# Last MLP layer and y store moved from a one-partition row to a [128, 2] column layout

A Trainium2 kernel in raw Bass, reviewed for correctness before it was run.

## The reference

~~~python
import numpy as np
import jax
import jax.numpy as jnp
def _softmax(x, axis=-1):
    return jax.nn.softmax(x, axis=axis)
def _gelu(x):
    return jax.nn.gelu(x, approximate=True)
def _silu(x):
    return jax.nn.silu(x)
def _sigmoid(x):
    return jax.nn.sigmoid(x)
def _layernorm(x, axis=-1, eps=1e-05):
    m = jnp.mean(x, axis=axis, keepdims=True)
    v = jnp.var(x, axis=axis, keepdims=True)
    return (x - m) / jnp.sqrt(v + eps)
def _scatter_add(tgt, idx, src, axis=0):
    return tgt.at[idx].add(src)
def _segment_sum(src, seg, n):
    return jax.ops.segment_sum(src, seg, n)
kernel_name = 'mk_dlrm_tower_d1_rec_r8_927fab'
def setup_inputs(seed: int=0):
    np.random.seed(seed)
    _w = jnp.asarray
    def _rec_inputs():
        import jax
        import jax.numpy as jnp
        _tk = jax.random.key(seed)
        ids = jnp.stack([jax.random.randint(jax.random.fold_in(_tk, 200 + f), (2048,), 0, v, jnp.int32) for f, v in enumerate([1250, 125000, 1250, 1250, 1250, 1000, 1250, 1000, 12500, 1000, 1250, 1000, 1250, 1000, 1250, 12500, 12500, 12500, 12500, 12500, 1000, 1250, 12500, 1250, 1250, 1000])], axis=1)
        tbl_0 = 0.05 * jax.random.normal(jax.random.fold_in(_tk, 500 + 0), (1250, 128), jnp.float32)
        tbl_1 = 0.05 * jax.random.normal(jax.random.fold_in(_tk, 500 + 1), (125000, 128), jnp.float32)
        tbl_2 = 0.05 * jax.random.normal(jax.random.fold_in(_tk, 500 + 2), (1250, 128), jnp.float32)
        tbl_3 = 0.05 * jax.random.normal(jax.random.fold_in(_tk, 500 + 3), (1250, 128), jnp.float32)
        tbl_4 = 0.05 * jax.random.normal(jax.random.fold_in(_tk, 500 + 4), (1250, 128), jnp.float32)
        tbl_5 = 0.05 * jax.random.normal(jax.random.fold_in(_tk, 500 + 5), (1000, 128), jnp.float32)
        tbl_6 = 0.05 * jax.random.normal(jax.random.fold_in(_tk, 500 + 6), (1250, 128), jnp.float32)
        tbl_7 = 0.05 * jax.random.normal(jax.random.fold_in(_tk, 500 + 7), (1000, 128), jnp.float32)
        tbl_8 = 0.05 * jax.random.normal(jax.random.fold_in(_tk, 500 + 8), (12500, 128), jnp.float32)
        tbl_9 = 0.05 * jax.random.normal(jax.random.fold_in(_tk, 500 + 9), (1000, 128), jnp.float32)
        tbl_10 = 0.05 * jax.random.normal(jax.random.fold_in(_tk, 500 + 10), (1250, 128), jnp.float32)
        tbl_11 = 0.05 * jax.random.normal(jax.random.fold_in(_tk, 500 + 11), (1000, 128), jnp.float32)
        tbl_12 = 0.05 * jax.random.normal(jax.random.fold_in(_tk, 500 + 12), (1250, 128), jnp.float32)
        tbl_13 = 0.05 * jax.random.normal(jax.random.fold_in(_tk, 500 + 13), (1000, 128), jnp.float32)
        tbl_14 = 0.05 * jax.random.normal(jax.random.fold_in(_tk, 500 + 14), (1250, 128), jnp.float32)
        tbl_15 = 0.05 * jax.random.normal(jax.random.fold_in(_tk, 500 + 15), (12500, 128), jnp.float32)
        tbl_16 = 0.05 * jax.random.normal(jax.random.fold_in(_tk, 500 + 16), (12500, 128), jnp.float32)
        tbl_17 = 0.05 * jax.random.normal(jax.random.fold_in(_tk, 500 + 17), (12500, 128), jnp.float32)
        tbl_18 = 0.05 * jax.random.normal(jax.random.fold_in(_tk, 500 + 18), (12500, 128), jnp.float32)
        tbl_19 = 0.05 * jax.random.normal(jax.random.fold_in(_tk, 500 + 19), (12500, 128), jnp.float32)
        tbl_20 = 0.05 * jax.random.normal(jax.random.fold_in(_tk, 500 + 20), (1000, 128), jnp.float32)
        tbl_21 = 0.05 * jax.random.normal(jax.random.fold_in(_tk, 500 + 21), (1250, 128), jnp.float32)
        tbl_22 = 0.05 * jax.random.normal(jax.random.fold_in(_tk, 500 + 22), (12500, 128), jnp.float32)
        tbl_23 = 0.05 * jax.random.normal(jax.random.fold_in(_tk, 500 + 23), (1250, 128), jnp.float32)
        tbl_24 = 0.05 * jax.random.normal(jax.random.fold_in(_tk, 500 + 24), (1250, 128), jnp.float32)
        tbl_25 = 0.05 * jax.random.normal(jax.random.fold_in(_tk, 500 + 25), (1000, 128), jnp.float32)
        _rk = jax.random.fold_in(_tk, 7)
        r_dense_features = -0.000520686 + 1.00062 * jax.random.normal(jax.random.fold_in(_rk, 101), (2048, 128), jnp.float32)
        W_top1 = 0.0405887 * jax.random.normal(jax.random.fold_in(_tk, 801), (607, 512), jnp.float32)
        W_top2 = 0.0441942 * jax.random.normal(jax.random.fold_in(_tk, 802), (512, 256), jnp.float32)
        W_top3 = 0.0625 * jax.random.normal(jax.random.fold_in(_tk, 803), (256, 1), jnp.float32)
        b_top1 = jnp.zeros((512,), jnp.float32)
        b_top2 = jnp.zeros((256,), jnp.float32)
        return (r_dense_features, ids, tbl_0, tbl_1, tbl_2, tbl_3, tbl_4, tbl_5, tbl_6, tbl_7, tbl_8, tbl_9, tbl_10, tbl_11, tbl_12, tbl_13, tbl_14, tbl_15, tbl_16, tbl_17, tbl_18, tbl_19, tbl_20, tbl_21, tbl_22, tbl_23, tbl_24, tbl_25, W_top1, b_top1, W_top2, b_top2, W_top3)
    r_dense_features, ids, tbl_0, tbl_1, tbl_2, tbl_3, tbl_4, tbl_5, tbl_6, tbl_7, tbl_8, tbl_9, tbl_10, tbl_11, tbl_12, tbl_13, tbl_14, tbl_15, tbl_16, tbl_17, tbl_18, tbl_19, tbl_20, tbl_21, tbl_22, tbl_23, tbl_24, tbl_25, W_top1, b_top1, W_top2, b_top2, W_top3 = _rec_inputs()
    def _L0_rec_setup():
        import jax, jax.numpy as jnp
        import numpy as np
        F = 26
        N = F + 1
        _TRIU_I, _TRIU_J = np.triu_indices(N, k=1)
        key = jax.random.key(seed)
        k1, k2 = jax.random.split(key)
        B, D = (2048, 128)
        dense_features = jax.random.normal(k1, (B, D), dtype=jnp.float32)
        sparse_features = jax.random.normal(k2, (B, F, D), dtype=jnp.float32)
        return {'dense_features': dense_features, 'sparse_features': sparse_features}
    _L0_rec_all = _L0_rec_setup()
    _L0_rec_in = {k: v for k, v in _L0_rec_all.items() if k in ()}
    del _L0_rec_all
    return {'r_dense_features': r_dense_features, 'ids': ids, 'tbl_0': tbl_0, 'tbl_1': tbl_1, 'tbl_2': tbl_2, 'tbl_3': tbl_3, 'tbl_4': tbl_4, 'tbl_5': tbl_5, 'tbl_6': tbl_6, 'tbl_7': tbl_7, 'tbl_8': tbl_8, 'tbl_9': tbl_9, 'tbl_10': tbl_10, 'tbl_11': tbl_11, 'tbl_12': tbl_12, 'tbl_13': tbl_13, 'tbl_14': tbl_14, 'tbl_15': tbl_15, 'tbl_16': tbl_16, 'tbl_17': tbl_17, 'tbl_18': tbl_18, 'tbl_19': tbl_19, 'tbl_20': tbl_20, 'tbl_21': tbl_21, 'tbl_22': tbl_22, 'tbl_23': tbl_23, 'tbl_24': tbl_24, 'tbl_25': tbl_25, 'W_top1': W_top1, 'b_top1': b_top1, 'W_top2': W_top2, 'b_top2': b_top2, 'W_top3': W_top3}
def reference(r_dense_features, ids, tbl_0, tbl_1, tbl_2, tbl_3, tbl_4, tbl_5, tbl_6, tbl_7, tbl_8, tbl_9, tbl_10, tbl_11, tbl_12, tbl_13, tbl_14, tbl_15, tbl_16, tbl_17, tbl_18, tbl_19, tbl_20, tbl_21, tbl_22, tbl_23, tbl_24, tbl_25, W_top1, b_top1, W_top2, b_top2, W_top3):
    import jax
    import jax.numpy as jnp
    def _L0_rec_ref(dense_features, sparse_features):
        import jax, jax.numpy as jnp
        import numpy as np
        F = 26
        N = F + 1
        _TRIU_I, _TRIU_J = np.triu_indices(N, k=1)
        combined = jnp.concatenate([dense_features[:, None, :], sparse_features], axis=1)
        interactions = jnp.einsum('bnd,bmd->bnm', combined, combined)
        interactions_flat = interactions[:, _TRIU_I, _TRIU_J]
        return jnp.concatenate([dense_features, interactions_flat], axis=1)
    e = jnp.stack([tbl_0[ids[:, 0]], tbl_1[ids[:, 1]], tbl_2[ids[:, 2]], tbl_3[ids[:, 3]], tbl_4[ids[:, 4]], tbl_5[ids[:, 5]], tbl_6[ids[:, 6]], tbl_7[ids[:, 7]], tbl_8[ids[:, 8]], tbl_9[ids[:, 9]], tbl_10[ids[:, 10]], tbl_11[ids[:, 11]], tbl_12[ids[:, 12]], tbl_13[ids[:, 13]], tbl_14[ids[:, 14]], tbl_15[ids[:, 15]], tbl_16[ids[:, 16]], tbl_17[ids[:, 17]], tbl_18[ids[:, 18]], tbl_19[ids[:, 19]], tbl_20[ids[:, 20]], tbl_21[ids[:, 21]], tbl_22[ids[:, 22]], tbl_23[ids[:, 23]], tbl_24[ids[:, 24]], tbl_25[ids[:, 25]]], axis=1)
    z = _L0_rec_ref(r_dense_features, e)
    z = z.reshape(z.shape[0], -1)
    h = jnp.concatenate([z, r_dense_features], axis=1)
    h = jnp.maximum(h @ W_top1 + b_top1, 0.0)
    h = jnp.maximum(h @ W_top2 + b_top2, 0.0)
    y = h @ W_top3
    return y
_drawn_inputs = setup_inputs
def setup_inputs(seed=0):
    import zlib
    import numpy as np
    out = dict(_drawn_inputs(seed))
    spreads = {'b_top1': (0.0, 0.1), 'b_top2': (0.0, 0.1)}
    factors = {}
    for name, (base, spread) in spreads.items():
        noise = np.random.default_rng([zlib.crc32(name.encode()), seed]).standard_normal(out[name].shape)
        drawn = base * np.exp(spread * noise) if base else spread * noise
        out[name] = jnp.asarray(drawn.astype(out[name].dtype))
    for name, factor in factors.items():
        out[name] = (out[name] * factor).astype(out[name].dtype)
    return out
~~~

## The kernel before

This version passed the check below.

~~~python
from contextlib import ExitStack
import numpy as np
import concourse.bass as bass
from concourse import mybir
ALU = mybir.AluOpType
ACT = mybir.ActivationFunctionType
F32 = mybir.dt.float32
F32R = mybir.dt.float32r
I32 = mybir.dt.int32
B, D, TABLES = 2048, 128, 26
NODES = TABLES + 1
P = 128
TILE = 128
GROUP = 2 * TILE
TILES, GROUPS = B // TILE, B // GROUP
RING = 4
QUAD = 4
SLOT = P // QUAD
PAD = SLOT - NODES
BLOCK = 32
BLOCKS = GROUP // QUAD // BLOCK
NPAIRS = NODES * (NODES - 1) // 2
ZSPLIT = [0, 5, 11, 26]
ZSLICES = len(ZSPLIT) - 1
H1, H2 = 512, 256
ROWS = 125
SPRAY = 112
ONE_HOT = [5, 7, 9, 11, 13, 20, 25]
GATHERED = [f for f in range(TABLES) if f not in ONE_HOT]
NG, NO = len(GATHERED), len(ONE_HOT)
ORDER = [0] + [1 + f for f in GATHERED] + [1 + f for f in ONE_HOT]
TGROUPS = -(-NG // 4)
QBANKS = TILE // QUAD // 4
GRAM_SIDE = [0, 1, 0, 0]
MAXSLICE = 4
ONE_HOT_SLOTS = 7
ONE_HOT_BESIDE = [2, 3, 4, 6, 7, 8, 10]
def pair_start(n):
    return n * (2 * NODES - n - 1) // 2
ZROWS = [pair_start(b) - pair_start(a) for a, b in zip(ZSPLIT, ZSPLIT[1:])]
ZAT = [sum(ZROWS[:c]) + sum(PAD + n + 1 for n in ZSPLIT[:c + 1]) for c in range(ZSLICES)]
_last = [(n, 2) for n in reversed(range(ZSPLIT[2], ZSPLIT[3]))]
_rest = [(n, c) for pair in zip(reversed(range(ZSPLIT[0], ZSPLIT[1])), reversed(range(ZSPLIT[1] + 1, ZSPLIT[2])))
         for c, n in enumerate(pair)] + [(ZSPLIT[1], 1)]
TURN_ORDER = [x for i, last in enumerate(_last) for x in [last] + _rest[i:i + 1]]
STEPS = ([("pairs", c) for c in range(ZSLICES)] + [("layer1", m) for m in range(H1 // P)]
         + [("layer2", m) for m in range(H2 // P)] + [("layer3", 0)])
STEP_AT = {step: i for i, step in enumerate(STEPS)}
AFTER_UNIT = {2: STEPS[0:3], 3: STEPS[3:5], 4: STEPS[5:7], 5: STEPS[7:9], 6: STEPS[9:10]}
TURN_AFTER = {1: [0], 2: [1], 3: [2], 4: [3], 5: [4]}
TURN_AFTER_FIRST = {5: [0, 1, 2], 6: [3, 4]}
SPLIT_AFTER = {3: [0], 5: [1], 6: [2], 7: [3], 9: [4], 11: [5], 13: [6]}
ACT_TAILS = 2
SPLIT_AHEAD = 3
TURNED_BY = [1 + max(i for i, (_, c) in enumerate(TURN_ORDER) if c == slice_c) for slice_c in range(ZSLICES)]
def build(nc, dense_cols, ids_rows, ids_cols, tables, w1, w2, vectors, y):
    slices = [tables[f].shape[0] // ROWS for f in ONE_HOT]
    assert all(tables[f].shape[0] == ROWS * n for f, n in zip(ONE_HOT, slices))
    assert sorted(q for after in TURN_AFTER.values() for q in after) == list(range(TGROUPS))
    assert sum(ZROWS) == NPAIRS and max(ZROWS) <= P and len(STEPS) % 2 == 0 and len(TURN_ORDER) == NODES - 1
    with ExitStack() as ctx:
        def sb(name, shape, dt=F32):
            return ctx.enter_context(nc.sbuf_tensor(name, shape, dt))
        def bank(name):
            return ctx.enter_context(nc.psum_tensor(name, [P, 512], F32))
        def sem(name):
            return ctx.enter_context(nc.semaphore(name))
        ident = sb("ident", [P, P])
        row_number_i = sb("row_number_i", [P, 2, max(slices)], I32)
        row_number = sb("row_number", [P, 2, max(slices)])
        index = sb("index", [P, TILES * NG], I32)
        index_now = sb("index_now", [P, RING, NG], I32)
        w1d = sb("w1d", [P, H1])
        w1z = sb("w1z", [P, ZSLICES, H1])
        w2s = sb("w2s", [P, H1 // P, H2])
        columns = sb("columns", [P, (H1 + 2 * H2) // P])
        b1s, b2s, w3s = (columns[:, a // P:b // P] for a, b in ((0, H1), (H1, H1 + H2), (H1 + H2, H1 + 2 * H2)))
        part_hi = [sb(f"part_hi{u}", [ROWS, n, D], F32R) for u, n in enumerate(slices)]
        part_lo = [sb(f"part_lo{u}", [ROWS, n, D], F32R) for u, n in enumerate(slices)]
        carrier = sb("carrier", [P, 1], I32)
        warm = sb("warm", [P, 1])
        rows = sb("rows", [P, RING, NG, D])
        ids_all = sb("ids_all", [P, NO, GROUP], I32)
        one_hot = sb("one_hot", [ROWS, ONE_HOT_SLOTS, MAXSLICE, GROUP], F32R)
        features = sb("features", [P, GROUP, SLOT])
        dense_t = sb("dense_t", [P, 2, GROUP])
        y_row = sb("y_row", [1, GROUP])
        widths = [(NODES - 1) * (GROUP // QUAD), BLOCKS * (ZAT[-1] + ZROWS[-1]), ZSLICES * GROUP]
        work = sb("work", [P, sum(widths)])
        products, by_sample, by_pair = (work[:, sum(widths[:i]):sum(widths[:i + 1])] for i in range(3))
        h1 = products[:, 0:H1 // P * GROUP].rearrange("p (m s) -> p m s", s=GROUP)
        h2 = products[:, H1 // P * GROUP:(H1 + H2) // P * GROUP].rearrange("p (m s) -> p m s", s=GROUP)
        products = products.rearrange("p (n g) -> p n g", g=GROUP // QUAD)
        by_sample = by_sample.rearrange("p (b n) -> p b n", b=BLOCKS)
        by_pair = by_pair.rearrange("p (c s) -> p c s", s=GROUP)
        late_rows = [rows[:, slot, :, :].rearrange("p n d -> p (n d)") for slot in (2, 3)]
        at = [sum(slices[:u]) * D for u in range(4)]
        stage = [area[0:ROWS, a:a + n * D] for n, (area, a) in zip(slices, (
            (work, at[0]), (work, at[1]), (work, at[2]), (late_rows[0], 0), (late_rows[0], slices[3] * D),
            (late_rows[1], 0), (late_rows[1], slices[5] * D)))]
        assert at[3] <= sum(widths)
        rows_ps = [bank(f"rows_ps{i}") for i in range(2)]
        lookup_ps = [bank(f"lookup_ps{i}") for i in range(2)]
        gram_ps = [bank(f"gram_ps{i}") for i in range(2)]
        mlp_ps = [bank(f"mlp_ps{i}") for i in range(2)]
        gram_ring = gram_ps + mlp_ps
        last_layer1 = lookup_ps + mlp_ps
        last_pairs = rows_ps + gram_ps[0:1]
        last_layer2 = rows_ps
        last_layer3 = gram_ps[1]
        index_landed = sem("index_landed")
        raw_landed = [sem(f"raw_landed{u}") for u in range(NO)]
        zeroth_ids_landed, first_ids_landed = sem("zeroth_ids_landed"), sem("first_ids_landed")
        ids_landed = [sem(f"ids_landed{u}") for u in range(NO)]
        rows_landed = [sem(f"rows_landed{i}") for i in range(RING)]
        w1d_landed = sem("w1d_landed")
        dense_t_landed = [sem(f"dense_t_landed{i}") for i in range(2)]
        weights_landed = sem("weights_landed")
        y_stored = sem("y_stored")
        cleared = sem("cleared")
        ident_ready = sem("ident_ready")
        iota_ready = sem("iota_ready")
        index_ready = sem("index_ready")
        row_number_ready = sem("row_number_ready")
        padding_ready = sem("padding_ready")
        lo_ready = sem("lo_ready")
        w1d_ready = sem("w1d_ready")
        one_hot_ready = sem("one_hot_ready")
        products_turned = sem("products_turned")
        y_copied = sem("y_copied")
        hi_ready = sem("hi_ready")
        lookup_copied = sem("lookup_copied")
        dense_copied = sem("dense_copied")
        pairs_copied = sem("pairs_copied")
        h1_ready = sem("h1_ready")
        h2_ready = sem("h2_ready")
        rows_copied = sem("rows_copied")
        gram_copied = [sem("gram_copied_act"), sem("gram_copied_dve")]
        one_hot_used = sem("one_hot_used")
        rows_turned = sem("rows_turned")
        gram_done = sem("gram_done")
        step_done = {kind: sem(f"{kind}_done") for kind in ("pairs", "layer1", "layer2", "layer3")}
        per_group = {"pairs": ZSLICES, "layer1": H1 // P, "layer2": H2 // P, "layer3": 1}
        step_copied = {"pairs": pairs_copied, "layer1": h1_ready, "layer2": h2_ready,
                       "layer3": y_copied}
        granules = []
        for u, n in enumerate(slices):
            parts = 2 * -(-n // (2 * MAXSLICE))
            granules += [(u, part.tolist()) for part in np.array_split(np.arange(n), parts)]
        NGRAN = len(granules)
        used_by = [sum(v <= u for v, _ in granules) for u in range(NO)]
        assert NGRAN % ONE_HOT_SLOTS == 0 and len(ONE_HOT_BESIDE) == ONE_HOT_SLOTS
        def load_tail(engine, u):
            engine.dma_start(stage[u][SPRAY:ROWS, :], raw_table(u)[SPRAY:ROWS, :]).then_inc(raw_landed[u], 16)
        def raw_table(u):
            return tables[ONE_HOT[u]].rearrange("(p c) d -> p (c d)", p=ROWS)
        def gram_copies(side, r):
            return sum(GRAM_SIDE[n % 4] == side for n in range(r))
        def copy_products(engine, copy, side, group, s, r, first):
            if GRAM_SIDE[r % 4] != side:
                return
            engine.wait_ge(gram_done, (group * 2 + s) * QBANKS + (r + 1))
            if first and s == 0 and gram_copies(side, r) == 0:
                engine.wait_ge(lo_ready, NO)
            g = s * (TILE // QUAD) + 4 * r
            for j in range(QUAD):
                part = slice(j * SLOT, (j + 1) * SLOT)
                src = gram_ring[r % 4][part, 0:4 * QUAD * (NODES - 1)].rearrange("p (w i m) -> p i m w", w=4, i=QUAD)[:, j, :, :]
                ev = copy(products[part, :, g:g + 4], src)
            ev.then_inc(gram_copied[side], 1)
        def for_tiles(late, turn, multiply):
            for r in range(QBANKS):
                multiply(0, r)
                if r < TGROUPS and not late:
                    turn(1, r)
            if late:
                for q in range(TGROUPS):
                    turn(1, q)
            for r in range(QBANKS):
                multiply(1, r)
        def turned_after(u, early):
            return (TURN_AFTER_FIRST if early else TURN_AFTER).get(u, [])
        def group_1(turn, odd):
            return type(turn) is int and turn == 0 and odd == 1
        def early(turn, odd):
            return type(turn) is int and turn == 0
        def late(turn, odd, last):
            return early(turn, odd) or last
        block = ctx.enter_context(nc.Block())
        def over_groups(engine, body):
            body(0, 0, True, False)
            body(0, 1, False, False)
            with engine.Fori(1, GROUPS // 2 - 1) as turn:
                body(turn, 0, False, False)
                body(turn, 1, False, False)
            body(GROUPS // 2 - 1, 0, False, False)
            body(GROUPS // 2 - 1, 1, False, True)
        @block.sync
        def _(sp):
            def load_ids(group, u):
                sp.dma_start(ids_all[:, u, :], ids_rows[group, u, :].partition_broadcast(P)).then_inc(ids_landed[u], 16)
            def load_dense(group, odd):
                sp.dma_start(dense_t[:, odd, :], dense_cols[:, bass.ds(group * GROUP, GROUP)]).then_inc(dense_t_landed[odd], 16)
            def store_y(group):
                sp.wait_ge(y_copied, group + 1)
                sp.dma_start(y[bass.ds(group * GROUP, GROUP), :].rearrange("(a s) o -> a (s o)", a=1), y_row[:]
                             ).then_inc(y_stored, 16)
            sp.dma_start(index[:], ids_cols).then_inc(index_landed, 16)
            for u in range(NO):
                sp.dma_start(stage[u][0:SPRAY, :], raw_table(u)[0:SPRAY, :]).then_inc(raw_landed[u], 16)
                if u == 0:
                    sp.dma_start(ids_all[:, 1:NO, :].rearrange("p u s -> p (u s)"),
                                 ids_rows[0, 1:NO, :].rearrange("u s -> (u s)").partition_broadcast(P)
                                 ).then_inc(first_ids_landed, 16)
                if u >= ACT_TAILS:
                    load_tail(sp, u)
            sp.dma_start(w1d[:], w1[0:D, :]).then_inc(w1d_landed, 16)
            sp.dma_start(dense_t[:].rearrange("p i s -> p (i s)"), w1[D + NPAIRS:, :]).then_inc(w1d_landed, 16)
            for c in range(ZSLICES):
                at = D + sum(ZROWS[:c])
                sp.dma_start(w1z[0:ZROWS[c], c, :], w1[at:at + ZROWS[c], :]).then_inc(weights_landed, 16)
            sp.dma_start(w2s[:], w2.rearrange("(c p) n -> p c n", p=P)).then_inc(weights_landed, 16)
            sp.dma_start(columns[:], vectors).then_inc(weights_landed, 16)
            def body(turn, odd, first, last):
                group = turn * 2 + odd
                if first:
                    sp.wait_ge(w1d_ready, 1)
                    load_dense(0, 0)
                    load_dense(1, 1)
                if not last:
                    for u in range(NO):
                        sp.wait_ge(one_hot_ready, group * NGRAN + used_by[u])
                        load_ids(group + 1, u)
                if not first:
                    if not last:
                        sp.wait_ge(step_done["layer1"], group * (H1 // P))
                        load_dense(group + 1, 1 - odd)
                    store_y(group - 1)
            over_groups(sp, body)
            store_y(GROUPS - 1)
            sp.wait_ge(y_stored, GROUPS * 16)
        @block.gpsimd
        def _(pool):
            for kind, n in enumerate((min(slices), max(slices))):
                nc.gpsimd.iota(row_number_i[:, kind, 0:n], [[1, n]], base=0, channel_multiplier=n).then_inc(iota_ready, 1)
            nc.gpsimd.memset(ident[:], 0.0).then_inc(cleared, 1)
            pool.wait_ge(cleared, 1)
            nc.gpsimd.affine_select(out=ident[:], in_=ident[:], compare_op=ALU.not_equal, fill=1.0, base=0,
                                    pattern=[[-1, P]], channel_multiplier=1).then_inc(ident_ready, 1)
            pool.wait_ge(index_landed, 16)
            def body(turn, first):
                for slot in range(RING):
                    tile = turn * RING + slot
                    if first and slot == 2:
                        pool.wait_ge(lo_ready, NO)
                    if not first:
                        pool.wait_ge(rows_turned, (tile - RING) * TGROUPS + TGROUPS)
                    nc.gpsimd.tensor_copy(index_now[:, slot, :], index[:, bass.ds(tile * NG, NG)]).then_inc(index_ready, 1)
                    pool.wait_ge(index_ready, tile + 1)
                    nc.gpsimd.tensor_tensor(carrier[:], index_now[:, slot, 0:1], index_now[:, slot, 0:1], ALU.add)
                    for i, f in enumerate(GATHERED):
                        nc.gpsimd.indirect_dma_start(
                            rows[:, slot, i, :], None, tables[f],
                            bass.IndirectOffsetOnAxis(ap=index_now[:, slot, i:i + 1], axis=0),
                        ).then_inc(rows_landed[slot], 16)
            body(0, True)
            with nc.gpsimd.Fori(1, TILES // RING) as turn:
                body(turn, False)
        @block.tensor
        def _(pe):
            def lookup(group, odd, u, first):
                out = lookup_ps[(odd * NO + u) % 2][:, 0:GROUP]
                if first:
                    pe.wait_ge(hi_ready, u + 1)
                    pe.wait_ge(lo_ready, u + 1)
                if not (first and u < 2):
                    pe.wait_ge(lookup_copied, group * NO + (u - 1))
                for g, (v, part) in enumerate(granules):
                    if v != u:
                        continue
                    pe.wait_ge(one_hot_ready, group * NGRAN + (g + 1))
                    for c in part:
                        for table in (part_hi[u], part_lo[u]):
                            mm = nc.tensor.matmul(out, table[:, c, :], one_hot[:, g % ONE_HOT_SLOTS, c - part[0], :],
                                                  start=(c == 0 and table is part_hi[u]),
                                                  stop=(c == slices[u] - 1 and table is part_lo[u]))
                    mm.then_inc(one_hot_used, 1)
            def turn_rows(turn, odd, s, q, first):
                tile, slot = (turn * 2 + odd) * 2 + s, 2 * odd + s
                if q == 0:
                    pe.wait_ge(rows_landed[slot], turn * (16 * NG) + 16 * NG)
                if not (first and s == 0 and q < 2):
                    pe.wait_ge(rows_copied, tile * TGROUPS + (q - 1))
                for n in range(4 * q, min(4 * q + 4, NG)):
                    mm = nc.tensor.transpose(rows_ps[(s * TGROUPS + q) % 2][:, (n % 4) * P:(n % 4 + 1) * P],
                                             rows[:, slot, n, :], ident[:])
                mm.then_inc(rows_turned, 1)
            def products_of(group, s, r, first):
                tile = group * 2 + s
                if r == 0:
                    pe.wait_ge(rows_copied, tile * TGROUPS + TGROUPS)
                    if s == 0:
                        pe.wait_ge(lookup_copied, group * NO + NO)
                        pe.wait_ge(dense_copied, group + 1)
                if not (first and s == 0 and r < 4):
                    side = GRAM_SIDE[r % 4]
                    pe.wait_ge(gram_copied[side], tile * gram_copies(side, QBANKS)
                               + (gram_copies(side, r + 1) - gram_copies(side, 4)))
                if s == 0 and r == 3 and not first:
                    pe.wait_ge(y_copied, group)
                for w in range(4):
                    c = s * TILE + (4 * r + w) * QUAD
                    mm = nc.tensor.matmul(gram_ring[r % 4][:, w * QUAD * (NODES - 1):(w + 1) * QUAD * (NODES - 1)],
                                          features[:, c:c + QUAD, :], features[:, c:c + QUAD, PAD:SLOT - 1],
                                          start=True, stop=True)
                mm.then_inc(gram_done, 1)
            def step(turn, odd, kind, n, first):
                group = turn * 2 + odd
                i = STEP_AT[kind, n]
                out = mlp_ps[i % 2][:, 0:GROUP]
                if i >= 2:
                    bk, bn = STEPS[i - 2]
                    pe.wait_ge(step_copied[bk], group * per_group[bk] + (bn + 1))
                if kind == "pairs":
                    pe.wait_ge(products_turned, group * (NODES - 1) + TURNED_BY[n])
                    for b in range(BLOCKS):
                        mm = nc.tensor.transpose(out[0:ZROWS[n], b * P:(b + 1) * P],
                                                 by_sample[:, b, ZAT[n]:ZAT[n] + ZROWS[n]], ident[:])
                elif kind == "layer1":
                    if n == 0:
                        pe.wait_ge(pairs_copied, group * ZSLICES + ZSLICES)
                        pe.wait_ge(dense_t_landed[odd], turn * 16 + 16)
                        if first:
                            pe.wait_ge(w1d_ready, 1)
                            pe.wait_ge(weights_landed, 16 * (ZSLICES + 2))
                    mm = nc.tensor.matmul(out, w1d[:, n * P:(n + 1) * P], dense_t[:, odd, :], start=True, stop=False)
                    for c in range(ZSLICES):
                        mm = nc.tensor.matmul(out, w1z[0:ZROWS[c], c, n * P:(n + 1) * P], by_pair[0:ZROWS[c], c, :],
                                              start=False, stop=(c == ZSLICES - 1))
                elif kind == "layer2":
                    if n == 0:
                        pe.wait_ge(h1_ready, group * (H1 // P) + H1 // P)
                    for c in range(H1 // P):
                        mm = nc.tensor.matmul(out, w2s[:, c, n * P:(n + 1) * P], h1[:, c, :],
                                              start=(c == 0), stop=(c == H1 // P - 1))
                else:
                    pe.wait_ge(h2_ready, group * (H2 // P) + H2 // P)
                    for c in range(H2 // P):
                        mm = nc.tensor.matmul(out[0:1, :], w3s[:, c:c + 1], h2[:, c, :],
                                              start=(c == 0), stop=(c == H2 // P - 1))
                mm.then_inc(step_done[kind], 1)
            pe.wait_ge(ident_ready, 1)
            pe.wait_ge(padding_ready, 1)
            def body(turn, odd, first, last):
                group = turn * 2 + odd
                for u in range(NO):
                    lookup(group, odd, u, first)
                    for q in turned_after(u, early(turn, odd)):
                        turn_rows(turn, odd, 0, q, first)
                    if not first:
                        for kind, n in AFTER_UNIT.get(u, []):
                            step(turn + odd - 1, 1 - odd, kind, n, group_1(turn, odd))
                for_tiles(late(turn, odd, last),
                          lambda s, q: turn_rows(turn, odd, s, q, first),
                          lambda s, r: products_of(group, s, r, first))
            over_groups(nc.tensor, body)
            group = GROUPS - 1
            for m in range(H1 // P):
                if last_layer1[m] is gram_ring[2]:
                    for side in range(2):
                        pe.wait_ge(gram_copied[side], TILES * gram_copies(side, QBANKS))
                nc.tensor.matmul(last_layer1[m][:, 0:GROUP], w1d[:, m * P:(m + 1) * P], dense_t[:, 1, :], start=True, stop=False)
            for c in range(ZSLICES):
                pe.wait_ge(products_turned, (group + 1) * (NODES - 1) + TURNED_BY[c])
                for b in range(BLOCKS):
                    mm = nc.tensor.transpose(last_pairs[c][0:ZROWS[c], b * P:(b + 1) * P],
                                             by_sample[:, b, ZAT[c]:ZAT[c] + ZROWS[c]], ident[:])
                mm.then_inc(step_done["pairs"], 1)
            for c in range(ZSLICES):
                pe.wait_ge(pairs_copied, group * ZSLICES + (c + 1))
                for m in range(H1 // P):
                    mm = nc.tensor.matmul(last_layer1[m][:, 0:GROUP], w1z[0:ZROWS[c], c, m * P:(m + 1) * P],
                                          by_pair[0:ZROWS[c], c, :], start=False, stop=(c == ZSLICES - 1))
                    if c == ZSLICES - 1:
                        mm.then_inc(step_done["layer1"], 1)
            for c in range(H1 // P):
                pe.wait_ge(h1_ready, group * (H1 // P) + (c + 1))
                for m in range(H2 // P):
                    mm = nc.tensor.matmul(last_layer2[m][:, 0:GROUP], w2s[:, c, m * P:(m + 1) * P], h1[:, c, :],
                                          start=(c == 0), stop=(c == H1 // P - 1))
                    if c == H1 // P - 1:
                        mm.then_inc(step_done["layer2"], 1)
            for c in range(H2 // P):
                pe.wait_ge(h2_ready, group * (H2 // P) + (c + 1))
                mm = nc.tensor.matmul(last_layer3[0:1, 0:GROUP], w3s[:, c:c + 1], h2[:, c, :],
                                      start=(c == 0), stop=(c == H2 // P - 1))
            mm.then_inc(step_done["layer3"], 1)
        @block.scalar
        def _(act):
            def upper_part(u):
                act.wait_ge(raw_landed[u], 32)
                nc.scalar.copy(part_hi[u][:].rearrange("p c d -> p (c d)"), stage[u]).then_inc(hi_ready, 1)
            def copy_rows(group, s, q):
                act.wait_ge(rows_turned, (group * 2 + s) * TGROUPS + (q + 1))
                n0, n1 = 4 * q, min(4 * q + 4, NG)
                nc.scalar.copy(features[:, s * TILE:(s + 1) * TILE, PAD + 1 + n0:PAD + 1 + n1],
                               rows_ps[(s * TGROUPS + q) % 2][:, 0:(n1 - n0) * P].rearrange("p (n b) -> p b n", b=P)
                               ).then_inc(rows_copied, 1)
            act.dma_start(ids_all[:, 0, :], ids_rows[0, 0, :].partition_broadcast(P)).then_inc(zeroth_ids_landed, 16)
            for u in range(ACT_TAILS):
                load_tail(act, u)
            act.wait_ge(padding_ready, 1)
            nc.scalar.activation(warm[:], features[:, 0, 0:1], ACT.Relu)
            for u in range(SPLIT_AHEAD):
                upper_part(u)
            def step(group, kind, n, first, banks):
                if kind == "layer3":
                    return
                src = (banks[n] if banks else mlp_ps[STEP_AT[kind, n] % 2])[:, 0:GROUP]
                act.wait_ge(step_done[kind], group * per_group[kind] + (n + 1))
                if kind == "pairs":
                    nc.scalar.copy(by_pair[0:ZROWS[n], n, :], src[0:ZROWS[n], :]).then_inc(pairs_copied, 1)
                elif kind == "layer1":
                    if n == 0 and first:
                        act.wait_ge(weights_landed, 16 * (ZSLICES + 2))
                    nc.scalar.activation(h1[:, n, :], src, ACT.Relu, bias=b1s[:, n:n + 1]).then_inc(h1_ready, 1)
                else:
                    nc.scalar.activation(h2[:, n, :], src, ACT.Relu, bias=b2s[:, n:n + 1]).then_inc(h2_ready, 1)
            def body(turn, odd, first, last):
                group = turn * 2 + odd
                for u in range(NO):
                    act.wait_ge(one_hot_used, group * NGRAN + used_by[u])
                    nc.scalar.copy(features[:, :, PAD + 1 + NG + u], lookup_ps[(odd * NO + u) % 2][:, 0:GROUP])\
                      .then_inc(lookup_copied, 1)
                    if first and u + SPLIT_AHEAD < NO:
                        upper_part(u + SPLIT_AHEAD)
                    for q in turned_after(u, early(turn, odd)):
                        copy_rows(group, 0, q)
                    if not first:
                        for kind, n in AFTER_UNIT.get(u, []):
                            step(group - 1, kind, n, group_1(turn, odd), None)
                    if u == NO - 2:
                        act.wait_ge(dense_t_landed[odd], turn * 16 + 16)
                        nc.scalar.copy(features[:, :, PAD].rearrange("p (b g j) -> p b j g", b=BLOCKS, j=QUAD),
                                       dense_t[:, odd, :].rearrange("p (b j g) -> p b j g", j=QUAD, g=BLOCK)
                                       ).then_inc(dense_copied, 1)
                for_tiles(late(turn, odd, last), lambda s, q: copy_rows(group, s, q),
                          lambda s, r: copy_products(act, nc.scalar.copy, 0, group, s, r, first))
            over_groups(nc.scalar, body)
            for kind, banks in (("pairs", last_pairs), ("layer1", last_layer1), ("layer2", last_layer2)):
                for n in range(len(banks)):
                    step(GROUPS - 1, kind, n, False, banks)
        @block.vector
        def _(dve):
            nc.vector.memset(features[:, :, 0:PAD], 0.0).then_inc(padding_ready, 1)
            dve.wait_ge(iota_ready, 2)
            for kind, n in enumerate((min(slices), max(slices))):
                nc.vector.tensor_copy(row_number[:, kind, 0:n], row_number_i[:, kind, 0:n])\
                  .then_inc(row_number_ready, 1)
            def split(u):
                dve.wait_ge(raw_landed[u], 32)
                dve.wait_ge(hi_ready, u + 1)
                nc.vector.tensor_tensor(part_lo[u][:].rearrange("p c d -> p (c d)"), stage[u],
                                        part_hi[u][:].rearrange("p c d -> p (c d)").bitcast(F32),
                                        ALU.subtract).then_inc(lo_ready, 1)
            def split_after(g):
                for u in SPLIT_AFTER.get(g, []):
                    split(u)
            def make_one_hot(group, g, very_first):
                u, part = granules[g]
                kind = int(slices[u] != min(slices))
                if very_first:
                    dve.wait_ge(zeroth_ids_landed if u == 0 else first_ids_landed, 16)
                elif part[0] == 0:
                    dve.wait_ge(ids_landed[u], group * 16)
                if not very_first or g >= ONE_HOT_SLOTS:
                    dve.wait_ge(one_hot_used, group * NGRAN + (g + 1 - ONE_HOT_SLOTS))
                for c in part:
                    ins = nc.vector.tensor_scalar(one_hot[:, g % ONE_HOT_SLOTS, c - part[0], :], ids_all[0:ROWS, u, :],
                                                  row_number[0:ROWS, kind, c:c + 1], None, ALU.is_equal)
                ins.then_inc(one_hot_ready, 1)
            dve.wait_ge(row_number_ready, 2)
            for g in range(ONE_HOT_SLOTS):
                make_one_hot(0, g, True)
                split_after(g)
            def turn_products(group, blocks=(0, BLOCKS), before=0):
                b0, b1 = blocks
                for side in range(2):
                    n_tile = gram_copies(side, QBANKS)
                    dve.wait_ge(gram_copied[side], group * (BLOCKS * n_tile) + b1 * n_tile)
                for n, c in TURN_ORDER:
                    if n + 1 < ZSPLIT[c + 1]:
                        dve.wait_ge(products_turned, group * (NODES - 1) + (before + TURN_ORDER.index((n + 1, c)) + 1))
                    at = ZAT[c] + pair_start(n) - pair_start(ZSPLIT[c]) - (PAD + n + 1)
                    nc.vector.transpose(by_sample[:, b0:b1, at:at + SLOT],
                                        products[:, n, b0 * BLOCK:b1 * BLOCK].rearrange("p (b g) -> p b g", g=BLOCK)
                                        ).then_inc(products_turned, 1)
            def copy_y(group, src, first):
                dve.wait_ge(step_done["layer3"], group + 1)
                if not first:
                    dve.wait_ge(y_stored, group * 16)
                nc.vector.tensor_copy(y_row[:].rearrange("p (b g j) -> p b j g", g=BLOCK, j=QUAD),
                                      src[0:1, 0:GROUP].rearrange("p (b j g) -> p b j g", j=QUAD, g=BLOCK)).then_inc(y_copied, 1)
            def body(turn_, odd, first, last):
                group = turn_ * 2 + odd
                if not first:
                    turn_products(group - 1)
                for g in range(ONE_HOT_SLOTS, NGRAN):
                    make_one_hot(group, g, first)
                    if first:
                        split_after(g)
                if first:
                    dve.wait_ge(w1d_landed, 32)
                    nc.vector.tensor_tensor(w1d[:], w1d[:], dense_t[:].rearrange("p i s -> p (i s)"), ALU.add).then_inc(w1d_ready, 1)
                else:
                    copy_y(group - 1, mlp_ps[STEP_AT["layer3", 0] % 2], group_1(turn_, odd))
                def multiply(s, r):
                    beside = s * QBANKS + r
                    if beside in ONE_HOT_BESIDE and not last:
                        make_one_hot(group + 1, ONE_HOT_BESIDE.index(beside), False)
                    copy_products(dve, nc.vector.tensor_copy, 1, group, s, r, first)
                def turn(s, q):
                    if last and q == 0:
                        turn_products(group, (0, 1))
                for_tiles(late(turn_, odd, last), turn, multiply)
            over_groups(nc.vector, body)
            turn_products(GROUPS - 1, (1, 2), NODES - 1)
            copy_y(GROUPS - 1, last_layer3, False)
def kernel(**inputs):
    import concourse.bacc as bacc
    from concourse.bass_utils import run_bass_kernel_spmd
    nc = bacc.Bacc("TRN2", target_bir_lowering=False, num_devices=1)
    arrays = {}
    def given(name, a):
        a = np.ascontiguousarray(a)
        arrays[f"in_{name}"] = a
        return nc.dram_tensor(f"in_{name}", a.shape, mybir.dt.from_np(a.dtype), kind="ExternalInput").ap()
    ids = np.asarray(inputs["ids"])
    w1 = np.asarray(inputs["W_top1"])
    place = {}
    for a in range(NODES):
        for b in range(a + 1, NODES):
            place[a, b] = D + pair_start(a) + b - a - 1
    pair_rows = [place[min(ORDER[a], ORDER[b]), max(ORDER[a], ORDER[b])]
                 for a in range(NODES) for b in range(a + 1, NODES)]
    w1_order = list(range(D)) + pair_rows + list(range(D + NPAIRS, 2 * D + NPAIRS))
    build(
        nc,
        given("dense_cols", np.asarray(inputs["r_dense_features"]).reshape(TILES, BLOCK, QUAD, D)
              .transpose(3, 0, 2, 1).reshape(D, B)),
        given("ids_rows", ids[:, ONE_HOT].reshape(GROUPS, GROUP, NO).transpose(0, 2, 1)),
        given("ids_cols", ids[:, GATHERED].reshape(TILES, TILE, NG).transpose(1, 0, 2).reshape(TILE, TILES * NG)),
        [given(f"tbl_{f}", inputs[f"tbl_{f}"]) for f in range(TABLES)],
        given("w1", w1[w1_order]),
        given("w2", inputs["W_top2"]),
        given("vectors", np.concatenate([np.asarray(inputs[n]).reshape(-1, P).T
                                         for n in ("b_top1", "b_top2", "W_top3")], axis=1)),
        nc.dram_tensor("out_y", (B, 1), F32, kind="ExternalOutput").ap(),
    )
    return run_bass_kernel_spmd(nc, [arrays], core_ids=[0]).results[0]["out_y"]
~~~

## The change

The last layer is turned round so that h2 is the stationary operand and the W_top3 column is the moving one. Each group's 256 results then land as two PSUM columns over 128 partitions instead of one row on partition 0. The permutation of samples inside a block of 128 is absorbed by the h2 access pattern (`"p (j g) -> p g j"`), so the vector engine's copy shrinks to a plain [128, 2] `tensor_copy`. The store to `y` then writes both tiles of a group from `y_columns`.

~~~diff
--- before.py
+++ after.py
@@ -83,9 +83,9 @@
         ids_all = sb("ids_all", [P, NO, GROUP], I32)
         one_hot = sb("one_hot", [ROWS, ONE_HOT_SLOTS, MAXSLICE, GROUP], F32R)
         features = sb("features", [P, GROUP, SLOT])
         dense_t = sb("dense_t", [P, 2, GROUP])
-        y_row = sb("y_row", [1, GROUP])
+        y_columns = sb("y_columns", [TILE, BLOCKS])
         widths = [(NODES - 1) * (GROUP // QUAD), BLOCKS * (ZAT[-1] + ZROWS[-1]), ZSLICES * GROUP]
         work = sb("work", [P, sum(widths)])
         products, by_sample, by_pair = (work[:, sum(widths[:i]):sum(widths[:i + 1])] for i in range(3))
         h1 = products[:, 0:H1 // P * GROUP].rearrange("p (m s) -> p m s", s=GROUP)
@@ -202,9 +202,9 @@
             def load_dense(group, odd):
                 sp.dma_start(dense_t[:, odd, :], dense_cols[:, bass.ds(group * GROUP, GROUP)]).then_inc(dense_t_landed[odd], 16)
             def store_y(group):
                 sp.wait_ge(y_copied, group + 1)
-                sp.dma_start(y[bass.ds(group * GROUP, GROUP), :].rearrange("(a s) o -> a (s o)", a=1), y_row[:]
+                sp.dma_start(y[bass.ds(group * GROUP, GROUP), :].rearrange("(b p) o -> p (b o)", p=TILE), y_columns[:]
                              ).then_inc(y_stored, 16)
             sp.dma_start(index[:], ids_cols).then_inc(index_landed, 16)
             for u in range(NO):
                 sp.dma_start(stage[u][0:SPRAY, :], raw_table(u)[0:SPRAY, :]).then_inc(raw_landed[u], 16)
@@ -313,8 +313,15 @@
                     mm = nc.tensor.matmul(gram_ring[r % 4][:, w * QUAD * (NODES - 1):(w + 1) * QUAD * (NODES - 1)],
                                           features[:, c:c + QUAD, :], features[:, c:c + QUAD, PAD:SLOT - 1],
                                           start=True, stop=True)
                 mm.then_inc(gram_done, 1)
+            def layer3(out):
+                for b in range(BLOCKS):
+                    for c in range(H2 // P):
+                        mm = nc.tensor.matmul(out[:, b:b + 1],
+                                              h2[:, c, b * TILE:(b + 1) * TILE].rearrange("p (j g) -> p g j", j=QUAD),
+                                              w3s[:, c:c + 1], start=(c == 0), stop=(c == H2 // P - 1))
+                return mm
             def step(turn, odd, kind, n, first):
                 group = turn * 2 + odd
                 i = STEP_AT[kind, n]
                 out = mlp_ps[i % 2][:, 0:GROUP]
@@ -389,12 +396,10 @@
                     mm = nc.tensor.matmul(last_layer2[m][:, 0:GROUP], w2s[:, c, m * P:(m + 1) * P], h1[:, c, :],
                                           start=(c == 0), stop=(c == H1 // P - 1))
                     if c == H1 // P - 1:
                         mm.then_inc(step_done["layer2"], 1)
-            for c in range(H2 // P):
-                pe.wait_ge(h2_ready, group * (H2 // P) + (c + 1))
-                mm = nc.tensor.matmul(last_layer3[0:1, 0:GROUP], w3s[:, c:c + 1], h2[:, c, :],
-                                      start=(c == 0), stop=(c == H2 // P - 1))
+            pe.wait_ge(h2_ready, group * (H2 // P) + H2 // P)
+            mm = layer3(last_layer3)
             mm.then_inc(step_done["layer3"], 1)
         @block.scalar
         def _(act):
             def upper_part(u):
@@ -498,10 +503,9 @@
             def copy_y(group, src, first):
                 dve.wait_ge(step_done["layer3"], group + 1)
                 if not first:
                     dve.wait_ge(y_stored, group * 16)
-                nc.vector.tensor_copy(y_row[:].rearrange("p (b g j) -> p b j g", g=BLOCK, j=QUAD),
-                                      src[0:1, 0:GROUP].rearrange("p (b j g) -> p b j g", j=QUAD, g=BLOCK)).then_inc(y_copied, 1)
+                nc.vector.tensor_copy(y_columns[:], src[:, 0:BLOCKS]).then_inc(y_copied, 1)
             def body(turn_, odd, first, last):
                 group = turn_ * 2 + odd
                 if not first:
                     turn_products(group - 1)
~~~

## The check

The check is the build for the chip, then a run in the instruction-level simulator with its race detector on. The run must end, and the outputs must be finite and agree with the reference within bounds. The ways it can end:

A. it passes
B. a data race: two accesses to the same memory (SBUF, PSUM or DRAM) that nothing orders, a PSUM bank conflict among them
C. a semaphore race: a wait that different increments can meet, or an increment or clear that is not ordered with a wait and can change what the wait sees
D. deadlock or hang: instructions wait on each other for ever, whether the build finds the cycle, the simulator stops, or the run times out
E. NaN or inf turns up in an output or on the way
F. wrong values: finite, but they differ from the reference by more than the check allows
G. a read of memory that was never written or still holds another tile's data, or an access out of bounds
H. the build refuses the kernel: no space, an operand or instruction that the hardware rules do not allow, or a check of the builder such as low-precision accumulation
I. the chip stops the program with an error

## The review, before the run

**Least trusted place: the producers behind `copy_y`.** `copy_y` has two callers.
- In the loop it takes `mlp_ps[STEP_AT["layer3", 0] % 2]`, which is `mlp_ps[1]` since layer3 is step 9. It covers groups 0 to 6.
- After the loop it takes `last_layer3`, for group 7.

The copy is now `y_columns[:]` from `src[:, 0:BLOCKS]`, so both producers must leave y in columns 0 and 1 of all 128 partitions.

The tail does so through `mm = layer3(last_layer3)`. The in-loop producer is the final branch of `step`, and the diff does not touch it. The hunk at -313 adds seven lines, and the next starts at -389/+396, so nothing between them moved. That branch still reads `nc.tensor.matmul(out[0:1, :], w3s[:, c:c + 1], h2[:, c, :], ...)`. It writes 256 results along partition 0 and nothing on partitions 1 to 127.

**What the copy picks up.** Odd steps use `mlp_ps[1]`: pairs 1, layer1 m=0 and m=2, layer2 m=0, then layer3.
- Partitions 1–127, columns 0 and 1, still hold the layer2 m=0 sums before bias and Relu, for positions 0 and 1.
- Partition 0 holds y of positions 0 and 1, which under the j,g permutation are samples 0 and 4.
- So `y_columns[0,0]` is right, and `y_columns[0,1]` receives sample 4 where sample 128 belongs.
- One of 256 values is right per group, over seven of eight groups. The rest are unrelated numbers, far outside any tolerance.

**NaN or unwritten read.** Layer2 m=0 wrote all 128 partitions and 256 columns of that bank in the same group, so the stale values are finite. Layer3's `start=True` clears written-bits over the quadrant it touches but not the data (the Trainium skill, "PSUM — Partial Sum Buffer"). The passing version already reads such columns: each gram bank takes four `start=True` matmuls before one copy.

**Race on the stale bytes.** Layer2 is read by ACT, which raises `h2_ready`. PE waits for `group * (H2 // P) + H2 // P` before layer3, and DVE waits on `step_done["layer3"]`. The chain orders even the stale partitions.

**Bank reuse.** The next writer of `mlp_ps[1]` is `gram_ring[3]`. It is held by `if s == 0 and r == 3 and not first: pe.wait_ge(y_copied, group)`, so the wider copy meets no PE write. ACT has finished with the bank by then.

**Tail bank.** `last_layer3` is `gram_ps[1]`. PE waited for `gram_copied` on both sides at m=2, so writing all four quadrants is safe. Of the gram banks, `last_pairs` uses only `gram_ps[0]`.

**`layer3` itself.** Column index g*4+j reads position j*32+g, matching the old copy's permutation. Output is [128, 1] per block. The two groups in one bank run one after the other on separate columns, so the second `start` harms nothing. A 3-D stationary operand already occurs in `features[:, c:c + QUAD, :]`, but there the free dims are contiguous, which those of the rearranged h2 are not.

**`y_columns` reuse.** DVE waits `y_stored >= group * 16` and SP waits `y_copied >= group + 1`. There is one store per group, and the final wait is `GROUPS * 16`. Counts are unchanged, so no new deadlock or semaphore ambiguity appears.

**Store.** `"(b p) o -> p (b o)"` maps partition p, column b to row b*128+p, which is correct. The DRAM side has a last-dim step of 128 elements, hence one descriptor per element (the Trainium skill, "DMA: Bandwidth & Descriptors"). That is 256 four-byte writes, slow but legal on the pages. For the store: A builder check on strided last dims is the one residual build risk, since no other DMA here has that form.

**Space.** `y_columns` needs 8 bytes per partition against 1 KiB for `y_row`.

Chances: A 1%, B 2%, C 1%, D 1%, E 1%, F 86%, G 2%, H 5%, I 1%.

Forecast: F

## The result

The version was refused by the build.

~~~text
ValueError: Your last dimension for out_y ap.ap=[[1, 128], [128, 2]] isn't contiguous! This results in O(n) DMAs for 1 element each. Fix or silence with `dma_start(..., allow_slow_non_contiguous=True)` or `with nc.allow_non_contiguous_dma(reason=...)`, which add [1, 1] padding
  line 239, in _: over_groups(sp, body)
  line 192, in over_groups: body(0, 1, False, False)
  line 238, in body: store_y(group - 1)
  line 206, in store_y: sp.dma_start(y[bass.ds(group * GROUP, GROUP), :].rearrange("(b p) o -> p (b o)", p=TILE), y_columns[:]
~~~

## The repair

A later version passed the same check. Against the failing version:

~~~diff
--- before.py
+++ after.py
@@ -48,7 +48,9 @@
 STEP_AT = {step: i for i, step in enumerate(STEPS)}
 AFTER_UNIT = {2: STEPS[0:3], 3: STEPS[3:5], 4: STEPS[5:7], 5: STEPS[7:9], 6: STEPS[9:10]}
 TURN_AFTER = {1: [0], 2: [1], 3: [2], 4: [3], 5: [4]}
-TURN_AFTER_FIRST = {5: [0, 1, 2], 6: [3, 4]}
+TURN_AFTER_AT_START = [{4: [0], 5: [1, 2, 3, 4]}, {5: [0, 1, 2], 6: [3, 4]}]
+EARLY = 4
+EARLY_GRANULES = 8
 SPLIT_AFTER = {3: [0], 5: [1], 6: [2], 7: [3], 9: [4], 11: [5], 13: [6]}
 ACT_TAILS = 2
 SPLIT_AHEAD = 3
@@ -84,7 +86,7 @@
         one_hot = sb("one_hot", [ROWS, ONE_HOT_SLOTS, MAXSLICE, GROUP], F32R)
         features = sb("features", [P, GROUP, SLOT])
         dense_t = sb("dense_t", [P, 2, GROUP])
-        y_columns = sb("y_columns", [TILE, BLOCKS])
+        y_row = sb("y_row", [1, GROUP])
         widths = [(NODES - 1) * (GROUP // QUAD), BLOCKS * (ZAT[-1] + ZROWS[-1]), ZSLICES * GROUP]
         work = sb("work", [P, sum(widths)])
         products, by_sample, by_pair = (work[:, sum(widths[:i]):sum(widths[:i + 1])] for i in range(3))
@@ -156,6 +158,9 @@
             return tables[ONE_HOT[u]].rearrange("(p c) d -> p (c d)", p=ROWS)
         def gram_copies(side, r):
             return sum(GRAM_SIDE[n % 4] == side for n in range(r))
+        def lookup_columns(odd, u):
+            at = u // 2 % 2 * GROUP
+            return lookup_ps[(odd * NO + u) % 2][:, at:at + GROUP]
         def copy_products(engine, copy, side, group, s, r, first):
             if GRAM_SIDE[r % 4] != side:
                 return
@@ -168,24 +173,23 @@
                 src = gram_ring[r % 4][part, 0:4 * QUAD * (NODES - 1)].rearrange("p (w i m) -> p i m w", w=4, i=QUAD)[:, j, :, :]
                 ev = copy(products[part, :, g:g + 4], src)
             ev.then_inc(gram_copied[side], 1)
-        def for_tiles(late, turn, multiply):
+        def for_tiles(late, turn, multiply, between=lambda: None):
             for r in range(QBANKS):
                 multiply(0, r)
                 if r < TGROUPS and not late:
                     turn(1, r)
+            between()
             if late:
                 for q in range(TGROUPS):
                     turn(1, q)
             for r in range(QBANKS):
                 multiply(1, r)
-        def turned_after(u, early):
-            return (TURN_AFTER_FIRST if early else TURN_AFTER).get(u, [])
-        def group_1(turn, odd):
-            return type(turn) is int and turn == 0 and odd == 1
+        def at_start(turn):
+            return type(turn) is int and turn == 0
+        def turned_after(u, turn, odd):
+            return (TURN_AFTER_AT_START[odd] if at_start(turn) else TURN_AFTER).get(u, [])
         def early(turn, odd):
-            return type(turn) is int and turn == 0
-        def late(turn, odd, last):
-            return early(turn, odd) or last
+            return EARLY if at_start(turn) and odd else 0
         block = ctx.enter_context(nc.Block())
         def over_groups(engine, body):
             body(0, 0, True, False)
@@ -203,7 +207,7 @@
                 sp.dma_start(dense_t[:, odd, :], dense_cols[:, bass.ds(group * GROUP, GROUP)]).then_inc(dense_t_landed[odd], 16)
             def store_y(group):
                 sp.wait_ge(y_copied, group + 1)
-                sp.dma_start(y[bass.ds(group * GROUP, GROUP), :].rearrange("(b p) o -> p (b o)", p=TILE), y_columns[:]
+                sp.dma_start(y[bass.ds(group * GROUP, GROUP), :].rearrange("(a s) o -> a (s o)", a=1), y_row[:]
                              ).then_inc(y_stored, 16)
             sp.dma_start(index[:], ids_cols).then_inc(index_landed, 16)
             for u in range(NO):
@@ -268,12 +272,14 @@
                 body(turn, False)
         @block.tensor
         def _(pe):
-            def lookup(group, odd, u, first):
-                out = lookup_ps[(odd * NO + u) % 2][:, 0:GROUP]
+            def lookup(group, odd, u, first, early=False):
+                out = lookup_columns(odd, u)
                 if first:
                     pe.wait_ge(hi_ready, u + 1)
                     pe.wait_ge(lo_ready, u + 1)
-                if not (first and u < 2):
+                if early:
+                    pe.wait_ge(lookup_copied, group * NO)
+                elif not (first and u < 2):
                     pe.wait_ge(lookup_copied, group * NO + (u - 1))
                 for g, (v, part) in enumerate(granules):
                     if v != u:
@@ -314,13 +320,6 @@
                                           features[:, c:c + QUAD, :], features[:, c:c + QUAD, PAD:SLOT - 1],
                                           start=True, stop=True)
                 mm.then_inc(gram_done, 1)
-            def layer3(out):
-                for b in range(BLOCKS):
-                    for c in range(H2 // P):
-                        mm = nc.tensor.matmul(out[:, b:b + 1],
-                                              h2[:, c, b * TILE:(b + 1) * TILE].rearrange("p (j g) -> p g j", j=QUAD),
-                                              w3s[:, c:c + 1], start=(c == 0), stop=(c == H2 // P - 1))
-                return mm
             def step(turn, odd, kind, n, first):
                 group = turn * 2 + odd
                 i = STEP_AT[kind, n]
@@ -361,15 +360,17 @@
             def body(turn, odd, first, last):
                 group = turn * 2 + odd
                 for u in range(NO):
-                    lookup(group, odd, u, first)
-                    for q in turned_after(u, early(turn, odd)):
+                    if u >= early(turn, odd):
+                        lookup(group, odd, u, first)
+                    for q in turned_after(u, turn, odd):
                         turn_rows(turn, odd, 0, q, first)
                     if not first:
                         for kind, n in AFTER_UNIT.get(u, []):
-                            step(turn + odd - 1, 1 - odd, kind, n, group_1(turn, odd))
-                for_tiles(late(turn, odd, last),
+                            step(turn + odd - 1, 1 - odd, kind, n, (at_start(turn) and odd == 1))
+                for_tiles(at_start(turn) or last,
                           lambda s, q: turn_rows(turn, odd, s, q, first),
-                          lambda s, r: products_of(group, s, r, first))
+                          lambda s, r: products_of(group, s, r, first),
+                          lambda: [lookup(1, 1, u, False, True) for u in range(EARLY) if first])
             over_groups(nc.tensor, body)
             group = GROUPS - 1
             for m in range(H1 // P):
@@ -397,8 +398,10 @@
                                           start=(c == 0), stop=(c == H1 // P - 1))
                     if c == H1 // P - 1:
                         mm.then_inc(step_done["layer2"], 1)
-            pe.wait_ge(h2_ready, group * (H2 // P) + H2 // P)
-            mm = layer3(last_layer3)
+            for c in range(H2 // P):
+                pe.wait_ge(h2_ready, group * (H2 // P) + (c + 1))
+                mm = nc.tensor.matmul(last_layer3[0:1, 0:GROUP], w3s[:, c:c + 1], h2[:, c, :],
+                                      start=(c == 0), stop=(c == H2 // P - 1))
             mm.then_inc(step_done["layer3"], 1)
         @block.scalar
         def _(act):
@@ -434,22 +437,24 @@
             def body(turn, odd, first, last):
                 group = turn * 2 + odd
                 for u in range(NO):
+                    if u == 0 and early(turn, odd):
+                        act.wait_ge(gram_done, group * (2 * QBANKS))
                     act.wait_ge(one_hot_used, group * NGRAN + used_by[u])
-                    nc.scalar.copy(features[:, :, PAD + 1 + NG + u], lookup_ps[(odd * NO + u) % 2][:, 0:GROUP])\
+                    nc.scalar.copy(features[:, :, PAD + 1 + NG + u], lookup_columns(odd, u))\
                       .then_inc(lookup_copied, 1)
                     if first and u + SPLIT_AHEAD < NO:
                         upper_part(u + SPLIT_AHEAD)
-                    for q in turned_after(u, early(turn, odd)):
+                    for q in turned_after(u, turn, odd):
                         copy_rows(group, 0, q)
                     if not first:
                         for kind, n in AFTER_UNIT.get(u, []):
-                            step(group - 1, kind, n, group_1(turn, odd), None)
+                            step(group - 1, kind, n, (at_start(turn) and odd == 1), None)
                     if u == NO - 2:
                         act.wait_ge(dense_t_landed[odd], turn * 16 + 16)
                         nc.scalar.copy(features[:, :, PAD].rearrange("p (b g j) -> p b j g", b=BLOCKS, j=QUAD),
                                        dense_t[:, odd, :].rearrange("p (b j g) -> p b j g", j=QUAD, g=BLOCK)
                                        ).then_inc(dense_copied, 1)
-                for_tiles(late(turn, odd, last), lambda s, q: copy_rows(group, s, q),
+                for_tiles(at_start(turn) or last, lambda s, q: copy_rows(group, s, q),
                           lambda s, r: copy_products(act, nc.scalar.copy, 0, group, s, r, first))
             over_groups(nc.scalar, body)
             for kind, banks in (("pairs", last_pairs), ("layer1", last_layer1), ("layer2", last_layer2)):
@@ -504,29 +509,35 @@
                 dve.wait_ge(step_done["layer3"], group + 1)
                 if not first:
                     dve.wait_ge(y_stored, group * 16)
-                nc.vector.tensor_copy(y_columns[:], src[:, 0:BLOCKS]).then_inc(y_copied, 1)
+                nc.vector.tensor_copy(y_row[:].rearrange("p (b g j) -> p b j g", g=BLOCK, j=QUAD),
+                                      src[0:1, 0:GROUP].rearrange("p (b j g) -> p b j g", j=QUAD, g=BLOCK)).then_inc(y_copied, 1)
             def body(turn_, odd, first, last):
                 group = turn_ * 2 + odd
                 if not first:
                     turn_products(group - 1)
-                for g in range(ONE_HOT_SLOTS, NGRAN):
+                for g in range(EARLY_GRANULES if early(turn_, odd) else ONE_HOT_SLOTS, NGRAN):
                     make_one_hot(group, g, first)
                     if first:
                         split_after(g)
                 if first:
                     dve.wait_ge(w1d_landed, 32)
                     nc.vector.tensor_tensor(w1d[:], w1d[:], dense_t[:].rearrange("p i s -> p (i s)"), ALU.add).then_inc(w1d_ready, 1)
+                    for g in range(ONE_HOT_SLOTS):
+                        make_one_hot(1, g, False)
                 else:
-                    copy_y(group - 1, mlp_ps[STEP_AT["layer3", 0] % 2], group_1(turn_, odd))
+                    copy_y(group - 1, mlp_ps[STEP_AT["layer3", 0] % 2], (at_start(turn_) and odd == 1))
                 def multiply(s, r):
                     beside = s * QBANKS + r
-                    if beside in ONE_HOT_BESIDE and not last:
+                    if first and s == 0 and r == QBANKS - 1:
+                        for g in range(ONE_HOT_SLOTS, EARLY_GRANULES):
+                            make_one_hot(1, g, False)
+                    if beside in ONE_HOT_BESIDE and not first and not last:
                         make_one_hot(group + 1, ONE_HOT_BESIDE.index(beside), False)
                     copy_products(dve, nc.vector.tensor_copy, 1, group, s, r, first)
                 def turn(s, q):
                     if last and q == 0:
                         turn_products(group, (0, 1))
-                for_tiles(late(turn_, odd, last), turn, multiply)
+                for_tiles(at_start(turn_) or last, turn, multiply)
             over_groups(nc.vector, body)
             turn_products(GROUPS - 1, (1, 2), NODES - 1)
             copy_y(GROUPS - 1, last_layer3, False)
~~~

## Why

**The fault.** The refused line is the new store in `store_y`:

`sp.dma_start(y[bass.ds(group * GROUP, GROUP), :].rearrange("(b p) o -> p (b o)", p=TILE), y_columns[:]`

`y` is `out_y`, shape (2048, 1), so consecutive samples are one element apart. A group is 256 rows. Splitting them as `(b p)` with p = 128 gives p a step of 1 and a count of 128, and b a step of 128 and a count of 2. The new order puts p first and `(b o)` last. That is exactly the pattern in the message, `[[1, 128], [128, 2]]`: the last dimension steps 128 elements, so each of its two elements is a separate run. One store becomes 256 runs of four bytes, and in this kernel the builder refuses that DMA unless it is told to allow it.

**When it fires.** `over_groups` traces `body(0, 0, True, False)` first. There `first` is true and the branch holding `store_y(group - 1)` is skipped. The next trip, `body(0, 1, False, False)`, has group 1 and calls `store_y(0)`, the first y store traced. It raises there, as the traceback shows. The simulator never started.

**The cure.** These repair lines remove the fault:
- `y_row = sb("y_row", [1, GROUP])` replaces `y_columns`.
- The store uses `.rearrange("(a s) o -> a (s o)", a=1), y_row[:]` again. Its last dimension is 256 elements at step 1, so the check has nothing to object to.
- `copy_y` again permutes into `y_row`, and the tail again writes `last_layer3[0:1, 0:GROUP]`. These follow from the row layout.

This cures the pattern; it does not silence the check. The same four pieces stand in the version before the change, which passed. The other changes are unrelated: `EARLY`, `EARLY_GRANULES`, `TURN_AFTER_AT_START`, `lookup_columns`, `between` and the early one-hot granules.

**What silencing would have left.** The message offers `allow_slow_non_contiguous=True`. By its wording that silences this check for the line, but the conversion was only half done. The in-loop layer3 branch of `step` still wrote `out[0:1, :]`; neither diff touches it. `copy_y` meanwhile read `src[:, 0:BLOCKS]` from that bank. Taken by itself, this mismatch makes `copy_y` take mostly leftover layer2 sums for groups 0 to 6. Restoring the row layout also removes this mismatch.

**Not settled.** No run shows the version past the refusal, so the second fault is not run: neither its effect nor whether another check would have met it first. Nor is it shown whether two stores, one per block of 128, would be accepted.

## On a chip

The Trainium skill's page "DMA: Bandwidth & Descriptors" says a strided last dimension becomes one descriptor per element and names no harm to values from that alone; the strided store itself was not run. Taken by itself, the code's in-loop mismatch between a row-wise producer and a column-wise copy would give wrong y on a chip too; that rests on reading the code, and is not run.

## The review in hindsight

The review named the cause but chose another letter. It worked out the step of 128 and the 256 four-byte writes, and even wrote "A builder check on strided last dims is the one residual build risk, since no other DMA here has that form", then gave H 5%.

The step that went wrong is the weight put on "slow but legal on the pages". The words hold for the pages, but the review let them stand for near-certain acceptance by the builder, although the check begins with the build and H covers a check of the builder.

The code held a hint. The other transfers were arranged so that the last dimension is contiguous: `dense_cols`, `ids_cols` and `vectors` are permuted on the host before they are handed over, and the old copy permuted y inside SBUF so that the store could be one row. A store that departs from all of these deserved more than a remainder.

The forecast of F rested on a real mismatch, the untouched `out[0:1, :]` in `step`, and that reading still stands in the code. It lies behind the build, so it could not be the first failure.

## What to carry to other kernels

When a change alters the layout of a DMA operand, write out the [step, count] pairs on both sides and look at the last one. If it steps more than one element with a count above one, expect a builder check like the one met here, which refused the transfer and names an explicit way to allow the slow form. A pattern that is merely slow on the chip can still stop the build, and a fault found in the values comes second to it.
